# A change to a kernel

A Trainium2 kernel in raw Bass. Each change is traced through the code before it is run; then its result is given, and at the end why.

## The inputs

From the reference program:

~~~python
kernel_name = 'mk_macaron_d1_jaxref_r8_a1b366'
_drawn_inputs = setup_inputs
def setup_inputs(seed: int=0):
    np.random.seed(seed)
    _w = jnp.asarray
    def _L0_attn_setup():
        import jax, jax.numpy as jnp
        import numpy as np
        import math
        B, L, D, H = (32, 64, 512, 32)
        HD = D // H
        key = jax.random.key(seed)
        ks = jax.random.split(key, 9)
        s = 1.0 / math.sqrt(D)
        return {'x': jax.random.normal(ks[0], (B, L, D), jnp.float32), 'Wq': jax.random.normal(ks[1], (D, D), jnp.float32) * s, 'bq': jax.random.normal(ks[2], (D,), jnp.float32) * s, 'Wk': jax.random.normal(ks[3], (D, D), jnp.float32) * s, 'bk': jax.random.normal(ks[4], (D,), jnp.float32) * s, 'Wv': jax.random.normal(ks[5], (D, D), jnp.float32) * s, 'bv': jax.random.normal(ks[6], (D,), jnp.float32) * s, 'Wo': jax.random.normal(ks[7], (D, D), jnp.float32) * s, 'bo': jax.random.normal(ks[8], (D,), jnp.float32) * s}
    _L0_attn_in = _L0_attn_setup()
    def _L0_ffn_setup():
        import jax, jax.numpy as jnp
        import numpy as np
        B, T, D_IN, D_OUT = (8, 256, 512, 512)
        N_LORAS, RANK = (16, 32)
        SCALING = 1.0
        key = jax.random.key(seed)
        ks = jax.random.split(key, 8)
        std = 1.0 / D_IN ** 0.5
        x = jax.random.normal(ks[0], (B, T, D_IN), dtype=jnp.float32)
        idx = jax.random.randint(ks[1], (B,), 0, N_LORAS)
        gate = jax.nn.one_hot(idx, N_LORAS, dtype=jnp.float32)
        kernel = jax.random.normal(ks[2], (D_IN, D_OUT), dtype=jnp.float32) * std
        bias = jnp.zeros((D_OUT,), dtype=jnp.float32)
        lora_A = jax.random.normal(ks[3], (N_LORAS, RANK, D_IN), dtype=jnp.float32) * std
        lora_B = jax.random.normal(ks[4], (N_LORAS, D_OUT, RANK), dtype=jnp.float32) * 0.01
        lora_A_shared = jax.random.normal(ks[5], (RANK, D_IN), dtype=jnp.float32) * std
        lora_B_shared = jax.random.normal(ks[6], (D_OUT, RANK), dtype=jnp.float32) * 0.01
        return {'x': x, 'gate': gate, 'kernel': kernel, 'bias': bias, 'lora_A': lora_A, 'lora_B': lora_B, 'lora_A_shared': lora_A_shared, 'lora_B_shared': lora_B_shared}
    _L0_ffn_in = _L0_ffn_setup()
    _d = {'L0_attn_x': _L0_attn_in['x'], 'L0_attn_Wq': _L0_attn_in['Wq'], 'L0_attn_bq': _L0_attn_in['bq'], 'L0_attn_Wk': _L0_attn_in['Wk'], 'L0_attn_bk': _L0_attn_in['bk'], 'L0_attn_Wv': _L0_attn_in['Wv'], 'L0_attn_bv': _L0_attn_in['bv'], 'L0_attn_Wo': _L0_attn_in['Wo'], 'L0_attn_bo': _L0_attn_in['bo'], 'L0_ffn_gate': _L0_ffn_in['gate'], 'L0_ffn_kernel': _L0_ffn_in['kernel'], 'L0_ffn_bias': _L0_ffn_in['bias'], 'L0_ffn_lora_A': _L0_ffn_in['lora_A'], 'L0_ffn_lora_B': _L0_ffn_in['lora_B'], 'L0_ffn_lora_A_shared': _L0_ffn_in['lora_A_shared'], 'L0_ffn_lora_B_shared': _L0_ffn_in['lora_B_shared']}
    _x0 = _d['L0_attn_x']
    _d['L0_attn_x'] = jax.random.normal(jax.random.fold_in(jax.random.key(seed), 1), (2, 1024, 512), dtype=_x0.dtype)
    del _x0
    return _d
def setup_inputs(seed=0):
    import zlib
    import numpy as np
    out = dict(_drawn_inputs(seed))
    spreads = {'L0_ffn_bias': (0.0, 0.1)}
    factors = {'L0_attn_bq': 8.0, 'L0_attn_bk': 8.0}
    for name, (base, spread) in spreads.items():
        noise = np.random.default_rng([zlib.crc32(name.encode()), seed]).standard_normal(out[name].shape)
        drawn = base * np.exp(spread * noise) if base else spread * noise
        out[name] = jnp.asarray(drawn.astype(out[name].dtype))
    for name, factor in factors.items():
        out[name] = (out[name] * factor).astype(out[name].dtype)
    return out
~~~

## The kernel

This version passes the check below. Parts that the changes do not touch are left out, as marked.

~~~python
from contextlib import ExitStack
import concourse.bass as bass
from concourse import mybir
F32 = mybir.dt.float32
F32R = mybir.dt.float32r
BF16 = mybir.dt.bfloat16
ALU = mybir.AluOpType
ACT = mybir.ActivationFunctionType
AX = mybir.AxisListType
P = 128
D = 512
NI = D // P
HD = 16
HEADS = D // HD
TOK = 2048
SEQ = 1024
BATCH = TOK // SEQ
CH = 512
CT = CH // P
NCH = TOK // CH
GROUPS = 8
GT = TOK // GROUPS // P
GC = GROUPS // NCH
LORAS = 16
RANK = 32
LCH = LORAS * RANK // P
EPS = 1e-5
FMIN = -3.0e38
HG = 4
NG = HEADS // HG
UNITS = BATCH * NG
VC = HD + 1
PARTS = 3
TERMS = [(0, 0), (0, 1), (0, 2), (1, 0), (1, 1), (2, 0)]
KROWS = HD * len(TERMS)
SROWS = KROWS + 2
NPACK = 3
LOADS = 3 * len(TERMS) + 1
QT = SEQ // P
STEPS = [(c, kt) for c in range(2) for kt in range(CT * (c + 1))]
NS = len(STEPS)
DIAG = [s for s, (c, kt) in enumerate(STEPS) if kt >= CT * c]
PBUF = 3
class Events:
    def __init__(self, sem, step=1, ahead=0):
        self.sem, self.step, self.ahead = sem, step, ahead
    def __getitem__(self, n):
        return self.sem, (n + (self.ahead + 1)) * self.step
def give_ahead(eng, events):
    for e in events:
        if e.ahead:
            eng.sem_inc(e.sem, e.ahead * e.step)
def project(pe, psum, left, right, done=None):
# ... lines 54 to 58 left out
    if done is not None:
        last.then_inc(done, 1)
def low_rank_down(pe, psum, a_fac, x_t, g, done):
    terms = [(0, 1), (1, 0), (0, 0)]
    for n, (a, b) in enumerate(terms):
        for ic in range(NI):
            last = pe.matmul(psum, a_fac[a][:, g, ic, :, :, :].rearrange("p n s r -> p (n s r)"), x_t[b][:, ic, g * GT * P:(g + 1) * GT * P],
                             start=(n == 0 and ic == 0), stop=(n == len(terms) - 1 and ic == NI - 1))
    last.then_inc(done, 1)
def group_a_hi(act, a_fac, a_all, g, group, done):
    src = a_all[:, :, bass.ds(group, 1), :].to_broadcast([P, NI, 2, RANK])
    act.activation(a_fac[0][:, g, :, :, 0, :], src, ACT.Copy).then_inc(done, 1)
def group_a_lo(dve, a_fac, a_all, g, group, done):
    src = a_all[:, :, bass.ds(group, 1), :].to_broadcast([P, NI, 2, RANK])
    dve.tensor_tensor(a_fac[1][:, g, :, :, 0, :], src, a_fac[0][:, g, :, :, 0, :].bitcast(F32), ALU.subtract).then_inc(done, 1)
def low_rank_up(pe, psum, h_t, b_fac, group, done):
    for h in (1, 0):
        last = pe.matmul(psum, h_t, b_fac[h][:, bass.ds(group, 1), :].rearrange("p a d -> p (a d)"),
                         start=False, stop=(h == 0))
    last.then_inc(done, 1)
def build(nc, x, wqT, wkT, wvT, woT, bq, bk, bv, bo, gate, ffn_w, ffn_b, lora_a, lora_b, lora_as, lora_bs, out):
    with ExitStack() as whole:
        def dram(name, shape, dt):
            return nc.dram_tensor(name, shape, dt, kind="Internal").ap()
        def sb(name, shape, dt=F32):
            return whole.enter_context(nc.sbuf_tensor(name, shape, dt))
        b_scr = dram("b_scr", (GROUPS * RANK, D), F32)
        x1_scr = dram("x1_scr", (TOK, D), F32)
        q_scr = dram("q_scr", (PARTS, BATCH * D, SEQ), BF16)
        k_scr = dram("k_scr", (PARTS, BATCH * D, SEQ), BF16)
        v_scr = dram("v_scr", (UNITS, SEQ, HG * VC), F32)
        o_scr = dram("o_scr", (UNITS, SEQ, HG * HD), F32)
        with ExitStack() as raw:
            w_ffn_raw = raw.enter_context(nc.sbuf_tensor("w_ffn_raw", [P, NI, D], F32))
            b_raw = raw.enter_context(nc.sbuf_tensor("b_raw", [P, GROUPS, D], F32))
        w_ffn_lo = sb("w_ffn_lo", [P, NI, D], F32R)
        b_lo = sb("b_lo", [P, GROUPS, D], F32R)
        w_ffn, b_fac = [sb("w_ffn_hi", [P, NI, D], F32R), w_ffn_lo], [sb("b_hi", [P, GROUPS, D], F32R), b_lo]
        ident = sb("ident", [P, P])
        causal = sb("causal", [P, CH])
        ps = whole.enter_context(nc.psum_tensor("ps", [P, 8, 512], F32))
        small = sb("small", [P, 8])
        neg_half, eps = small[:, 0:1], small[:, 1:2]
        half_bias = sb("half_bias", [P, D])
        a_all = sb("a_all", [P, NI, GROUPS, RANK])
        a_fac = [sb(f"a_fac{h}", [P, GC, NI, 2, 2, RANK], F32R) for h in range(2)]
        shared = (ident, causal, ps, neg_half, eps, half_bias, w_ffn, a_all, a_fac, b_fac)
        stage_a(nc, shared, w_ffn_raw, b_raw, x, wqT, wkT, wvT, bq, bk, bv, bo, gate, ffn_w, ffn_b, lora_a, lora_b, lora_as, lora_bs,
                b_scr, x1_scr, q_scr, k_scr, v_scr)
        stage_b(nc, ps, ident, causal, q_scr, k_scr, v_scr, o_scr)
        stage_c(nc, shared, woT, x1_scr, o_scr, out)
def stage_a(nc, shared, w_ffn_raw, b_raw, x, wqT, wkT, wvT, bq, bk, bv, bo, gate, ffn_w, ffn_b, lora_a, lora_b, lora_as, lora_bs,
            b_scr, x1_scr, q_scr, k_scr, v_scr):
    ident, causal, ps, neg_half, eps, half_bias, w_ffn, a_all, a_fac, b_fac = shared
    with ExitStack() as ctx:
        every = []
        QKBUF = 4
        def sb(name, shape, dt=F32):
            return ctx.enter_context(nc.sbuf_tensor("a_" + name, shape, dt))
        def events(name, step=1, ahead=0):
            every.append(Events(ctx.enter_context(nc.semaphore("a_" + name)), step, ahead))
            return every[-1]
        with ExitStack() as raw:
            w_raw = [raw.enter_context(nc.sbuf_tensor(f"a_w_{n}_raw", [P, NI, D], F32)) for n in "qkv"]
            lora_ab = [raw.enter_context(nc.sbuf_tensor(f"adapters_{n}", [P, LCH, D], F32)) for n in "ab"]
        w_lo = [sb(f"w_{n}_lo", [P, NI, D], F32R) for n in "qkv"]
        w_qkv = [[sb(f"w_{n}_hi", [P, NI, D], F32R), w_lo["qkv".index(n)]] for n in "qkv"]
        x_in = sb("x_in", [P, CT, D])
        x_n = sb("x_n", [P, CT, D])
        x_t = [sb(f"x_t{h}", [P, NI, CH], F32R) for h in range(2)]
        x1 = sb("x1", [P, CT, D])
        h_t = sb("h_t", [P, GC, GT * P], F32R)
        x1_b = sb("x1_b", [P, 2, D])
        stats, moments = sb("stats", [P, 2, CT, 6]), sb("moments", [P, 2, CT, 2])
        var_eps, rstd = sb("var_eps", [P, 2, CT]), sb("rstd", [P, 2, CT])
        qk = sb("qk", [P, QKBUF, CH])
        rest = sb("rest", [P, QKBUF, CH])
        parts = sb("parts", [P, QKBUF, PARTS, CH], BF16)
        v_tile = sb("v_tile", [P, 2, HEADS, VC])
        biases = sb("biases", [P, 2, D])
        b_qk = sb("b_qk", [P, 2, NI])
# ... lines 140 to 159 left out
        v_made, v_taken = events("v_made"), events("v_taken")
        v_out = [events(f"v_out{n}", 16, 1) for n in range(2)]
        qk_made, qk_taken = events("qk_made", ahead=1), events("qk_taken", ahead=CT)
        part1, rest_ok, part2, qk_cut = events("part1"), events("rest_ok"), events("part2"), events("qk_cut", ahead=QKBUF)
        parts_out = [events(f"parts_out{n}", 16, 1) for n in range(QKBUF)]
# ... lines 165 to 170 left out
        def _(sp):
            def load_x(tile, t):
                sp.dma_start(x_in[:, t:t + 1, :], x_view[:, bass.ds(tile, 1), :]).then_inc(x_loaded[t].sem, 16)
            def load_rows(dst, src, signal):
                sp.dma_start(dst, src.rearrange("(c p) d -> p c d", p=P)).then_inc(signal.sem, 16)
            sp.dma_start(gate_rows[:, :, :], gate.rearrange("(c p) b -> p c b", p=P)).then_inc(gate_in.sem, 16)
            load_x(0, 0)
# ... lines 178 to 183 left out
            for dst, src in ((half_bias[:, :], ffn_b), (biases[:, 0, :], bv), (biases[:, 1, :], bo),
                             (b_qk[:, 0, :], bq), (b_qk[:, 1, :], bk)):
                sp.dma_start(dst, src).then_inc(params_in.sem, 16)
            load_rows(w_raw[2][:, :, :], wvT, w_loaded[2])
            for half in range(2):
                sp.wait_ge(*up_taken[half])
                sp.dma_start(b_scr[half * P:(half + 1) * P, :], x1[:, half, :]).then_inc(up_out.sem, 16)
            sp.wait_ge(*up_out[1])
            for at in (0, 2 * RANK):
                sp.dma_start(b_raw[at:at + RANK, :, :],
                             b_scr.rearrange("(b r) d -> r b d", r=RANK)).then_inc(b_loaded.sem, 16)
                sp.dma_start(b_raw[at + RANK:at + 2 * RANK, :, :],
                             lora_bs.unsqueeze(1).to_broadcast([RANK, GROUPS, D])).then_inc(b_loaded.sem, 16)
            load_rows(w_raw[0][:, :, :], wqT, w_loaded[0])
            load_rows(w_raw[1][:, :, :], wkT, w_loaded[1])
            def chunk(i, last):
                row, half = i // 2, i % 2
                for t in range(CT):
                    if not last:
                        sp.wait_ge(*ffn_taken[i * CT + t])
                        load_x((i + 1) * CT + t, t)
                    sp.wait_ge(*x1b_made[i * CT + t])
                    sp.dma_start(x1_view[:, bass.ds(i * CT + t, 1), :],
                                 x1_b[:, t % 2:t % 2 + 1, :]).then_inc(x1_out[t % 2].sem, 16)
                for t in range(CT):
                    sp.wait_ge(*v_taken[i * CT + t])
                    dst = v_scr[bass.ds(row * NG, NG), bass.ds(half * CH + t * P, P), :].rearrange("g p v -> p g v")
                    src = v_tile[:, t % 2, :, :].rearrange("p (g h) v -> p g (h v)", g=NG)
                    sp.dma_start(dst, src).then_inc(v_out[t % 2].sem, 16)
                for j in range(2 * NI):
                    scr = (q_scr, k_scr)[j // NI]
                    sp.wait_ge(*qk_cut[i * 2 * NI + j])
                    dst = scr[:, bass.ds(row * D + (j % NI) * P, P), bass.ds(half * CH, CH)].rearrange("s p n -> p s n")
                    sp.dma_start(dst, parts[:, j % QKBUF, :, :]).then_inc(parts_out[j % QKBUF].sem, 16)
            with sp.Fori(0, NCH - 1) as i:
                chunk(i, False)
            chunk(NCH - 1, True)
            for n in range(2):
                sp.wait_ge(*x1_out[n][NCH * CT // 2 - 1])
                sp.wait_ge(*v_out[n][NCH * CT // 2 - 1])
            for out in parts_out:
                sp.wait_ge(*out[NCH * 2 * NI // QKBUF - 1])
        @block.gpsimd
        def _(pool):
            give_ahead(pool, every)
            pool.memset(delta[:, :], 0.0).then_inc(zeroed.sem, 1)
            for n in range(P // RANK):
                pool.wait_ge(*zeroed[n])
                pool.affine_select(out=delta[:, :], in_=delta[:, :], compare_op=ALU.not_equal, fill=1.0,
                                   base=-n * RANK, pattern=[[-1, RANK]], channel_multiplier=1).then_inc(zeroed.sem, 1)
            pool.memset(neg_half, -0.5).then_inc(consts.sem, 1)
            pool.memset(eps, EPS).then_inc(consts.sem, 1)
            pool.memset(ident[:, :], 0.0).then_inc(consts.sem, 1)
            pool.memset(causal[:, :], 0.0).then_inc(consts.sem, 1)
            pool.wait_ge(*consts[3])
            pool.affine_select(out=ident[:, :], in_=ident[:, :], compare_op=ALU.not_equal, fill=1.0, base=0,
                               pattern=[[-1, P]], channel_multiplier=1).then_inc(consts.sem, 1)
            pool.affine_select(out=causal[:, CH - P:CH], in_=causal[:, CH - P:CH], compare_op=ALU.is_ge,
                               fill=FMIN, base=0, pattern=[[-1, P]], channel_multiplier=1).then_inc(consts.sem, 1)
            pool.memset(v_tile[:, :, :, HD:VC], 1.0).then_inc(consts.sem, 1)
            def rstd_of(ln, i, t):
                pool.wait_ge(*mom_ok[ln][i * CT + t])
                pool.tensor_tensor(var_eps[:, ln, t:t + 1], moments[:, ln, t, 1:2], eps, ALU.add).then_inc(var_ok[ln].sem, 1)
                pool.wait_ge(*var_ok[ln][i * CT + t])
                pool.tensor_tensor(rstd[:, ln, t:t + 1], var_eps[:, ln, t:t + 1], neg_half,
                                   ALU.pow).then_inc(rstd_ok[ln].sem, 1)
            def add_bias(i, t):
                pool.wait_ge(*norm_ok[0][i * CT + t])
                pool.tensor_tensor(x_in[:, t, :], x_in[:, t, :], half_bias[:, :], ALU.add).then_inc(xb_made.sem, 1)
            def store_x1(i, t):
                pool.wait_ge(*ffn_taken[i * CT + t])
                pool.wait_ge(*x1_out[t % 2][i * (CT // 2) + t // 2 - 1])
                pool.tensor_tensor(x1_b[:, t % 2, :], x1[:, t, :], biases[:, 1, :], ALU.add).then_inc(x1b_made.sem, 1)
            def chunk(i, last):
                for t in range(CT):
                    rstd_of(1, i, t)
                    if t:
                        store_x1(i, t - 1)
                store_x1(i, CT - 1)
                if not last:
                    for t in range(CT):
                        rstd_of(0, i + 1, t)
                    for t in range(CT):
                        add_bias(i + 1, t)
            for t in range(CT):
                rstd_of(0, 0, t)
            pool.wait_ge(*params_in[0])
            pool.tensor_scalar(half_bias[:, :], half_bias[:, :], 0.5, None, ALU.mult).then_inc(scaled.sem, 1)
            pool.tensor_scalar(b_qk[:, 0, :], b_qk[:, 0, :], float(HD) ** -0.5, None, ALU.mult).then_inc(scaled.sem, 1)
            pool.wait_ge(*scaled[0])
            for t in range(CT):
                add_bias(0, t)
            with pool.Fori(0, NCH - 1) as i:
                chunk(i, False)
            chunk(NCH - 1, True)
        @block.scalar
        def _(act):
            def turn_hi(i, n):
                act.wait_ge(*turned[i * 2 * CT + n])
                if n >= CT:
                    act.wait_ge(*ffn_made[i * CT + n - CT])
                at = n % CT * P
                act.activation(x_t[0][:, :, at:at + P], ps[:, 2 + n % 2, :].rearrange("p (c n) -> p c n", c=NI),
                               ACT.Copy).then_inc(t_hi.sem, 1)
            def second_part(i, j):
                act.wait_ge(*rest_ok[i * 2 * NI + j])
                act.activation(parts[:, j % QKBUF, 1, :], rest[:, j % QKBUF, :], ACT.Copy).then_inc(part2.sem, 1)
            def weights(n):
                act.wait_ge(*w_loaded[n][0])
                if n < 2:
                    for half in range(2):
                        act.wait_ge(*up_made[half])
                act.activation(w_qkv[n][0][:, :, :], w_raw[n][:, :, :], ACT.Copy).then_inc(w_hi[n].sem, 1)
            def chunk(i, first):
                act.wait_ge(*qk_made[i * 2 * NI - 1])
                for n in range(CT):
                    turn_hi(i, n)
                for g in range(GC):
                    group_a_hi(act, a_fac, a_all, g, i * GC + g, a_hi.sem)
                for g in range(GC):
                    act.wait_ge(*h_made[i * GC + g])
                    act.wait_ge(*ffn_made[i * CT - 1])
                    act.activation(h_t[:, g, :], ps[:, g, 0:GT * P], ACT.Copy).then_inc(h_hi.sem, 1)
                if first:
                    act.wait_ge(*b_loaded[0])
                for g in range(GC):
                    group = bass.ds(i * GC + g, 1)
                    act.activation(b_fac[0][:, group, :], b_raw[:, group, :], ACT.Copy).then_inc(b_hi.sem, 1)
                if first:
                    weights(2)
                turn_hi(i, CT)
                turn_hi(i, CT + 1)
                if first:
                    weights(0)
                turn_hi(i, CT + 2)
                turn_hi(i, CT + 3)
                if first:
                    weights(1)
                    act.wait_ge(*scaled[1])
                for j in range(2 * NI):
                    kq, n = j // NI, i * 2 * NI + j
                    act.wait_ge(*qk_made[n])
                    act.wait_ge(*qk_cut[n - QKBUF])
                    act.activation(qk[:, j % QKBUF, :], ps[:, 4 + j % 4, :], ACT.Identity,
                                   bias=b_qk[:, kq, j % NI:j % NI + 1],
                                   scale=(float(HD) ** -0.5, 1.0)[kq]).then_inc(qk_taken.sem, 1)
                    if j:
                        second_part(i, j - 1)
                    act.wait_ge(*qk_taken[n])
                    act.wait_ge(*parts_out[j % QKBUF][i * (2 * NI // QKBUF) + j // QKBUF - 1])
                    act.activation(parts[:, j % QKBUF, 0, :], qk[:, j % QKBUF, :], ACT.Copy).then_inc(part1.sem, 1)
                second_part(i, 2 * NI - 1)
            act.wait_ge(*as_loaded[0])
# ... lines 337 to 351 left out
        def _(dve):
            def norm(ln, i, t, rows):
                dve.bn_stats(stats[:, ln, t, :], rows).then_inc(st_ok[ln].sem, 1)
                dve.wait_ge(*st_ok[ln][i * CT + t])
                dve.sem_inc(waited.sem, 1)
                dve.bn_aggr(moments[:, ln, t, :], stats[:, ln, t, :]).then_inc(mom_ok[ln].sem, 1)
            def norm_out(ln, i, t, rows):
                dve.wait_ge(*rstd_ok[ln][i * CT + t])
                dve.tensor_scalar(x_n[:, t, :], rows, moments[:, ln, t, 0:1], rstd[:, ln, t:t + 1],
                                  ALU.subtract, ALU.mult).then_inc(norm_ok[ln].sem, 1)
            def turn_lo(i, n):
                dve.wait_ge(*t_hi[i * 2 * CT + n])
                at = n % CT * P
                dve.tensor_tensor(x_t[1][:, :, at:at + P], ps[:, 2 + n % 2, :].rearrange("p (c n) -> p c n", c=NI),
                                  x_t[0][:, :, at:at + P].bitcast(F32), ALU.subtract).then_inc(t_cut.sem, 1)
            def lo_part(pair, raw, *at):
                return dve.tensor_tensor(pair[1][at], raw[at], pair[0][at].bitcast(F32), ALU.subtract)
            def weights(n):
                dve.wait_ge(*w_hi[n][0])
                lo_part(w_qkv[n], w_raw[n], slice(None), slice(None), slice(None)).then_inc(w_cut[n].sem, 1)
            def third_part(i, j):
                dve.wait_ge(*part2[i * 2 * NI + j])
# ... lines 374 to 383 left out
            def v_sum(i, t):
                dve.wait_ge(*v_made[i * CT + t])
                dve.wait_ge(*v_out[t % 2][i * (CT // 2) + t // 2 - 1])
                dve.tensor_tensor(v_tile[:, t % 2, :, 0:HD], ps[:, 4 + t, :].rearrange("p (h d) -> p h d", h=HEADS),
                                  biases[:, 0, :].rearrange("p (h d) -> p h d", h=HEADS), ALU.add).then_inc(v_taken.sem, 1)
            def chunk(i, first, last):
                for t in range(CT):
                    turn_lo(i, t)
# ... lines 392 to 398 left out
                for g in range(GC):
                    dve.wait_ge(*b_hi[i * GC + g])
                    lo_part(b_fac, b_raw, slice(None), bass.ds(i * GC + g, 1), slice(None)).then_inc(b_cut.sem, 1)
                if first:
                    weights(2)
# ... lines 404 to 451 left out
            for ic in range(NI):
                dve.wait_ge(*wf_hi[ic])
                lo_part(w_ffn, w_ffn_raw, slice(None), ic, slice(None)).then_inc(wf_cut.sem, 1)
            for half in range(2):
                dve.wait_ge(*up_made[half])
# ... lines 457 to 465 left out
        def _(pe):
            def turn(i, n):
# ... lines 468 to 472 left out
                mm.then_inc(turned.sem, 1)
            def rows(t):
                return lambda h, ic: x_t[h][:, ic, t * P:(t + 1) * P]
            def ffn_base(i, t):
# ... lines 477 to 512 left out
            def chunk(i):
                turn(i, 0)
                turn(i, 1)
                ffn_base(i, 0)
                turn(i, 2)
                turn(i, 3)
                ffn_base(i, 1)
                down(i, 0)
                down(i, 1)
                ffn_base(i, 2)
                up(i, 0)
                up(i, 1)
                ffn_base(i, 3)
                up(i, 2)
                up(i, 3)
                turn(i, CT)
                turn(i, CT + 1)
                v_rows(i, 0)
                turn(i, CT + 2)
                v_rows(i, 1)
                turn(i, CT + 3)
                v_rows(i, 2)
                v_rows(i, 3)
                for j in range(2 * NI):
                    at = j % NI * P
                    if j < CT:
                        pe.wait_ge(*v_taken[i * CT + j])
                    else:
                        pe.wait_ge(*qk_taken[i * 2 * NI + j - CT])
                    pe.wait_ge(*w_cut[j // NI][0])
                    project(pe, ps[:, 4 + j % 4, :], lambda h, ic: w_qkv[j // NI][h][:, ic, at:at + P],
                            lambda h, ic: x_t[h][:, ic, :], qk_made.sem)
            with pe.Fori(0, NCH) as i:
                chunk(i)
def score_jobs():
    first = [("max", 0, h, q, 0, (q + 1) * P) for q in range(CT) for h in range(HG)]
    second = []
    for q in range(CT):
        for h in range(HG):
            second += [("max", 1, h, q, 0, CH), ("max", 1, h, q, CH, (q + 1) * P)]
    return first, second
def stage_b(nc, ps, ident, causal, q_scr, k_scr, v_scr, o_scr):
    with ExitStack() as ctx:
        every = []
        def sb(name, shape, dt=F32):
            return ctx.enter_context(nc.sbuf_tensor("b_" + name, shape, dt))
        def events(name, step=1, ahead=0):
            every.append(Events(ctx.enter_context(nc.semaphore("b_" + name)), step, ahead))
            return every[-1]
        S_BANK, O_BANK, RING, NRING = 0, 4, 5, 3
        AHEAD = 2
        q_pack = [sb(f"q_pack{n}", [SROWS, 2, HG, CH], BF16) for n in range(NPACK)]
        k_pack = [sb(f"k_pack{n}", [SROWS, HG, SEQ], BF16) for n in range(NPACK)]
        v_pack = [sb(f"v_pack{n}", [P, QT, HG * VC]) for n in range(NPACK)]
        probs = sb("probs", [P, PBUF, HG, CH])
        top = sb("top", [P, 4, HG * CT])
        neg_top = sb("neg_top", [HG * CT, 2, 2, P], BF16)
        o_t = sb("o_t", [P, 2, CH])
        inv = sb("inv", [P, 2, HG * CT])
        o_rows = sb("o_rows", [P, 2, HG * CT, HD])
        def width(s):
            c, kt = STEPS[s]
            return CH - max(0, kt - CT * c) * P
        first, second = score_jobs()
        ring_start = first + [("turn", 0)] + second
        J0 = len(ring_start)
# ... lines 579 to 593 left out
        OUT_LAG = 0
        by_step = jobs_by_step()
        ring = sum(by_step, [])
        J = len(ring)
        tail = [[("turn", 1)] if s == 0 else [("out", 0)] if s == CT + OUT_LAG else [("out", 1)] if s == NS - 1 else []
                for s in range(NS)]
        EMPTY = (20, 36)
        slot = [n + sum(n >= e for e in EMPTY) for n in range(J)]
        SLOTS = J + len(EMPTY)
        SHIFT = -J0 % NRING
        assert SLOTS % NRING == 0
        def bank(n):
            return RING + slot[n] % NRING
        def earlier(n):
            s = slot[n]
            while True:
                s -= NRING
                if s < 0:
                    return slot.index(s + SLOTS) - J
                if s in slot:
                    return slot.index(s)
        def ring_of(more):
            return ring if more else sum(tail, [])
        loaded = [events(f"loaded{n}", 16 * LOADS) for n in range(NPACK)]
        ones_ok = events("ones_ok", NPACK * 2 + 1)
        ring_made, ring_taken = events("ring_made"), events("ring_taken", ahead=NRING)
        top_ok, neg_hi = events("top_ok"), events("neg_hi")
        neg_in = [events(f"neg_in{c}", 32, 1) for c in range(2)]
        s_made, s_taken = events("s_made"), events("s_taken", ahead=2)
        masked = events("masked")
        pv_made = events("pv_made", ahead=PBUF)
        o_taken = events("o_taken", ahead=1)
        inv_ok = events("inv_ok")
        o_out = [events(f"o_out{c}", 16, 1) for c in range(2)]
        waited = events("waited")
        block = ctx.enter_context(nc.Block())
        TRIPLES = (UNITS - 2) // NPACK
        def over_units(eng, unit):
            with eng.Fori(0, TRIPLES) as i:
                for r in range(NPACK):
                    unit(i * NPACK + r, r, i, True, True)
            for u in range(TRIPLES * NPACK, UNITS):
                unit(u, u % NPACK, u // NPACK, u + 1 < UNITS, u + 2 < UNITS)
        @block.sync
        def _(sp):
            def load(u, r):
                rows = HG * HD
                for n, (q_part, k_part) in enumerate(TERMS):
                    at = slice(n * HD, (n + 1) * HD)
                    for c in range(2):
                        src = q_scr[q_part, bass.ds(u * rows, rows), c * CH:(c + 1) * CH].rearrange("(h d) n -> d h n", h=HG)
                        sp.dma_start(q_pack[r][at, c, :, :], src).then_inc(loaded[r].sem, 16)
                    src = k_scr[k_part, bass.ds(u * rows, rows), :].rearrange("(h d) n -> d h n", h=HG)
                    sp.dma_start(k_pack[r][at, :, :], src).then_inc(loaded[r].sem, 16)
                src = v_scr[bass.ds(u, 1), :, :].rearrange("a (t p) v -> p (a t) v", p=P)
                sp.dma_start(v_pack[r][:, :, :], src).then_inc(loaded[r].sem, 16)
            def neg_rows(u, r, c, taken):
                sp.wait_ge(*taken)
                for part in range(2):
                    sp.dma_start(q_pack[r][KROWS + part:KROWS + part + 1, c, :, :].rearrange("a h n -> a (h n)"),
                                 neg_top[:, c, part, :]).then_inc(neg_in[c].sem, 16)
            def store(u, c, taken):
                sp.wait_ge(*taken)
                dst = o_scr[bass.ds(u, 1), c * CH:(c + 1) * CH, :].rearrange("a (t p) v -> p (a t) v", p=P)
                sp.dma_start(dst, o_rows[:, c, :, :].rearrange("p (t h) d -> p t (h d)", t=CT)).then_inc(o_out[c].sem, 16)
            def unit(u, r, i, more, more2):
                neg_rows(u, r, 1, ring_taken[u * J + (J0 + ring.index(("turn", 1)))])
                if more2:
                    sp.wait_ge(*pv_made[u * NS - 1])
                    load(u + 2, (r + 2) % NPACK)
                outs = [n for n, job in enumerate(ring_of(more)) if job[0] == "out"]
                store(u, 0, ring_taken[u * J + (J0 + outs[0])])
                if more:
                    neg_rows(u + 1, (r + 1) % NPACK, 0, ring_taken[u * J + (J0 + ring.index(("turn", 0)))])
                store(u, 1, ring_taken[u * J + (J0 + outs[1])])
            load(0, 0)
            load(1, 1)
            neg_rows(0, 0, 0, ring_taken[len(first)])
            over_units(sp, unit)
            for c in range(2):
                sp.wait_ge(*o_out[c][UNITS - 1])
        @block.gpsimd
        def _(pool):
            give_ahead(pool, every)
            for n in range(NPACK):
                pool.memset(k_pack[n][KROWS:SROWS, :, :], 1.0).then_inc(ones_ok.sem, 1)
            def unit(u, r, i, more, more2):
                for s in DIAG:
                    pool.wait_ge(*s_taken[u * 2 * NS + 2 * s + 1])
                    pool.sem_inc(waited.sem, 1)
                    block_ = probs[:, s % PBUF, :, 0:P]
                    pool.affine_select(out=block_, in_=block_, compare_op=ALU.is_ge, fill=0.0, base=0,
                                       pattern=[[0, HG], [1, P]], channel_multiplier=-1).then_inc(masked.sem, 1)
            with pool.Fori(0, UNITS) as u:
                unit(u, None, None, None, None)
        @block.scalar
        def _(act):
            def exps(u, s):
                c, kt = STEPS[s]
                width = CH - max(0, kt - CT * c) * P
                act.wait_ge(*pv_made[u * NS + s - PBUF])
                for half in range(2):
                    act.wait_ge(*s_made[u * 2 * NS + 2 * s + half])
                    act.activation(probs[:, s % PBUF, 2 * half:2 * half + 2, 0:width],
                                   ps[:, S_BANK + 2 * half:S_BANK + 2 * half + 2, 0:width], ACT.Exp).then_inc(s_taken.sem, 1)
            def take_out(u, c):
                last = [n for n, (cc, _) in enumerate(STEPS) if cc == c][-1]
                act.wait_ge(*pv_made[u * NS + last])
                act.activation(o_t[:, c, :], ps[:, O_BANK, :], ACT.Copy).then_inc(o_taken.sem, 1)
            def unit(u, more):
                for s in range(1, NS):
                    exps(u, s)
                    if s == CT:
                        take_out(u, 0)
                if more:
                    exps(u + 1, 0)
                take_out(u, 1)
            act.wait_ge(*ones_ok[0])
            exps(0, 0)
            with act.Fori(0, UNITS - 1) as u:
                unit(u, True)
            unit(UNITS - 1, False)
        @block.vector
        def _(dve):
            dve.memset(ps[:, O_BANK, :], 0.0).then_inc(ones_ok.sem, 1)
            for n in range(NPACK):
                dve.memset(q_pack[n][KROWS:SROWS, :, :, :], 0.0).then_inc(ones_ok.sem, 1)
            def job(what, n, n_bank, u):
                dve.wait_ge(*ring_made[n])
                if what[0] == "max":
                    _, c, h, q, a, w = what
                    at = h * CT + q
                    if a == 0 and w == CH and c == 1:
                        dve.tensor_reduce(top[:, 1, at:at + 1], ps[:, n_bank, :], AX.X, ALU.max).then_inc(ring_taken.sem, 1)
                    else:
                        dve.sem_inc(waited.sem, 1)
                        dve.tensor_tensor_reduce(ps[:, n_bank, 0:w], ps[:, n_bank, 0:w], causal[:, CH - w:CH], 1.0, FMIN,
                                                 ALU.add, ALU.max, top[:, 2 * c, at:at + 1]).then_inc(ring_taken.sem, 1)
                elif what[0] == "turn":
                    c = what[1]
                    dve.wait_ge(*neg_in[c][(u + (1 - c)) - 1])
                    dve.tensor_scalar(neg_top[:, c, 0, :], ps[0:HG * CT, n_bank, 0:P], -1.0, None,
                                      ALU.mult).then_inc(neg_hi.sem, 1)
                    dve.wait_ge(*neg_hi[u * 2 + (2 - c)])
                    dve.scalar_tensor_tensor(out=neg_top[:, c, 1, :], in0=ps[0:HG * CT, n_bank, 0:P], scalar=-1.0,
                                             in1=neg_top[:, c, 0, :], op0=ALU.mult,
                                             op1=ALU.subtract).then_inc(ring_taken.sem, 1)
                else:
                    c = what[1]
                    banks = ps[:, n_bank, :].rearrange("p (n v) -> p n v", v=32)
                    dve.reciprocal(inv[:, c, :].unsqueeze(2), banks[:, :, HD:VC]).then_inc(inv_ok.sem, 1)
                    dve.wait_ge(*inv_ok[u * 2 + c])
                    dve.wait_ge(*o_out[c][u - 1])
                    dve.tensor_tensor(o_rows[:, c, :, :], banks[:, :, 0:HD],
                                      inv[:, c, :].unsqueeze(2).to_broadcast([P, HG * CT, HD]),
                                      ALU.mult).then_inc(ring_taken.sem, 1)
            def join_top(u, n):
                dve.wait_ge(*ring_taken[n])
                dve.tensor_tensor(top[:, 3, :], top[:, 1, :], top[:, 2, :], ALU.max).then_inc(top_ok.sem, 1)
            for n, what in enumerate(ring_start):
                job(what, n, RING + (n + SHIFT) % NRING, -1)
            join_top(0, J0 - 1)
            def unit(u, r, i, more, more2):
                for n, what in enumerate(ring_of(more)):
                    job(what, u * J + (J0 + n), bank(n), u)
                    if what == second[-1]:
                        join_top(u + 1, u * J + (J0 + n))
            with dve.Fori(0, UNITS - 1) as u:
                unit(u, None, None, True, True)
            unit(UNITS - 1, None, None, False, False)
        @block.tensor
        def _(pe):
            def job(what, n, n_bank, free, r, u, half0):
                pe.wait_ge(*ring_taken[free])
                if what[0] == "max":
                    _, c, h, q, a, w = what
                    mm = pe.matmul(ps[:, n_bank, 0:w], q_pack[r][0:KROWS, c, h, q * P:(q + 1) * P], k_pack[r][0:KROWS, h, a:a + w],
                                   start=True, stop=True)
                elif what[0] == "turn":
                    c = what[1]
                    if c == 0:
                        pe.wait_ge(*ring_taken[half0])
                    else:
                        pe.wait_ge(*top_ok[u])
                    mm = pe.transpose(ps[0:HG * CT, n_bank, 0:P], top[:, 3 * c, :], ident[:, :])
                else:
                    c = what[1]
                    pe.wait_ge(*o_taken[u * 2 + c])
                    for q in range(CT):
                        mm = pe.transpose(ps[:, n_bank, q * P:(q + 1) * P], o_t[:, c, q * P:(q + 1) * P], ident[:, :])
                mm.then_inc(ring_made.sem, 1)
            def scores(u, r, s, half):
                c, kt = STEPS[s]
                skip = max(0, kt - CT * c) * P
                if half == 0 and (s == 0 or STEPS[s - 1][0] != c):
                    pe.wait_ge(*neg_in[c][u])
                pe.wait_ge(*s_taken[u * 2 * NS + 2 * s + half - 2])
                for h in range(2 * half, 2 * half + 2):
                    mm = pe.matmul(ps[:, S_BANK + h, 0:CH - skip], k_pack[r][:, h, kt * P:(kt + 1) * P],
                                   q_pack[r][:, c, h, skip:CH], start=True, stop=True)
                mm.then_inc(s_made.sem, 1)
            def values(u, r, s):
                c, kt = STEPS[s]
                skip = max(0, kt - CT * c) * P
                if s in DIAG:
                    pe.wait_ge(*masked[u * len(DIAG) + DIAG.index(s)])
                else:
                    pe.wait_ge(*s_taken[u * 2 * NS + 2 * s + 1])
                if kt == 0:
                    pe.wait_ge(*o_taken[u * 2 + c - 1])
                for h in range(HG):
                    mm = pe.matmul(ps[32 * h:32 * h + VC, O_BANK, skip:CH], v_pack[r][:, kt, h * VC:(h + 1) * VC],
                                   probs[:, s % PBUF, h, 0:CH - skip], start=(kt == 0),
                                   stop=(kt == CT * (c + 1) - 1))
                mm.then_inc(pv_made.sem, 1)
            pe.wait_ge(*ones_ok[0])
            pe.wait_ge(*loaded[0][0])
            for n, what in enumerate(ring_start):
                job(what, n, RING + (n + SHIFT) % NRING, n - NRING, 0, -1, len(first) - 1)
            for s in range(AHEAD):
                scores(0, 0, s, 0)
                scores(0, 0, s, 1)
            def unit(u, r, i, more, more2):
                if more:
                    nr, ni = (r + 1) % NPACK, i + (r + 1) // NPACK
                    pe.wait_ge(*loaded[nr][ni])
                n = 0
                for s in range(NS):
                    jobs = (by_step if more else tail)[s]
                    for place in range(3):
                        if place != 1 and s + AHEAD < NS:
                            scores(u, r, s + AHEAD, place // 2)
                        elif place != 1 and more:
                            scores(u + 1, (r + 1) % NPACK, s + AHEAD - NS, place // 2)
                        elif place == 1:
                            values(u, r, s)
# ... lines 830 to 834 left out
def stage_c(nc, shared, woT, x1_scr, o_scr, out):
    ident, causal, ps, neg_half, eps, half_bias, w_ffn, a_all, a_fac, b_fac = shared
    with ExitStack() as ctx:
        every = []
        def sb(name, shape, dt=F32):
            return ctx.enter_context(nc.sbuf_tensor("c_" + name, shape, dt))
        def events(name, step=1, ahead=0):
            every.append(Events(ctx.enter_context(nc.semaphore("c_" + name)), step, ahead))
            return every[-1]
# ... lines 844 to 870 left out
        def _(sp):
            def load(i, row, half):
                for t in range(CT):
                    src = o_scr[bass.ds(row * NG, NG), bass.ds(half * CH + t * P, P), :].rearrange("g p v -> p g v")
                    sp.dma_start(o_in[:, t, :].rearrange("p (g v) -> p g v", g=NG), src).then_inc(o_loaded.sem, 16)
            load(0, 0, 0)
            sp.dma_start(w_in[:, :, :], woT.rearrange("(c p) d -> p c d", p=P)).then_inc(w_loaded.sem, 16)
            sp.dma_start(x1_in[:, :, :], x1_view[:, 0:CT, :]).then_inc(x1_loaded.sem, 16)
            def chunk(i, last):
                if not last:
                    sp.wait_ge(*turned[i * 2 * CT + CT - 1])
                    load(i + 1, (i + 1) // 2, (i + 1) % 2)
                    sp.wait_ge(*proj_taken[i * CT + CT - 1])
                    sp.dma_start(x1_in[:, :, :], x1_view[:, bass.ds((i + 1) * CT, CT), :]).then_inc(x1_loaded.sem, 16)
                for t in range(CT):
                    sp.wait_ge(*ffn_taken[i * CT + t])
                    sp.dma_start(out_view[:, bass.ds(i * CT + t, 1), :], y[:, t % 2:t % 2 + 1, :]).then_inc(y_out[t % 2].sem, 16)
            with sp.Fori(0, NCH - 1) as i:
                chunk(i, False)
            chunk(NCH - 1, True)
            for n in range(2):
                sp.wait_ge(*y_out[n][NCH * CT // 2 - 1])
        @block.gpsimd
        def _(pool):
            give_ahead(pool, every)
            with pool.Fori(0, NCH) as i:
                for t in range(CT):
                    pool.wait_ge(*mom_ok[i * CT + t])
                    pool.tensor_tensor(var_eps[:, t:t + 1], moments[:, t, 1:2], eps, ALU.add).then_inc(var_ok.sem, 1)
                    pool.wait_ge(*var_ok[i * CT + t])
                    pool.tensor_tensor(rstd[:, t:t + 1], var_eps[:, t:t + 1], neg_half, ALU.pow).then_inc(rstd_ok.sem, 1)
                    pool.wait_ge(*ffn_taken[i * CT + t - CT])
                    pool.tensor_tensor(x2_b[:, t, :], x2[:, t, :], half_bias[:, :], ALU.add).then_inc(x2b_made.sem, 1)
        @block.scalar
        def _(act):
            act.wait_ge(*w_loaded[0])
            act.activation(w_out[0][:, :, :], w_in[:, :, :], ACT.Copy).then_inc(w_hi.sem, 1)
            def turn_hi(i, n):
                act.wait_ge(*turned[i * 2 * CT + n])
                at = n % CT * P
                act.activation(x_t[n // CT][0][:, :, at:at + P], ps[:, 2 + n % 2, :].rearrange("p (c n) -> p c n", c=NI),
                               ACT.Copy).then_inc(t_hi.sem, 1)
            with act.Fori(0, NCH) as i:
                act.wait_ge(*proj_made[i * CT - 1])
                act.wait_ge(*ffn_made[i * CT - 1])
                for n in range(CT):
                    turn_hi(i, n)
                for g in range(GC):
                    group_a_hi(act, a_fac, a_all, g, i * GC + g, a_hi.sem)
                for n in range(CT, 2 * CT):
                    turn_hi(i, n)
                for g in range(GC):
                    act.wait_ge(*h_made[i * GC + g])
                    act.activation(h_t[:, g, :], ps[:, g, 0:GT * P], ACT.Copy).then_inc(h_hi.sem, 1)
        @block.vector
        def _(dve):
            def turn_lo(i, n):
                dve.wait_ge(*t_hi[i * 2 * CT + n])
                at = n % CT * P
                dve.tensor_tensor(x_t[n // CT][1][:, :, at:at + P], ps[:, 2 + n % 2, :].rearrange("p (c n) -> p c n", c=NI),
                                  x_t[n // CT][0][:, :, at:at + P].bitcast(F32), ALU.subtract).then_inc(t_cut.sem, 1)
            def take_ffn(i, t):
                dve.wait_ge(*ffn_made[i * CT + t])
# ... lines 934 to 1017 left out
def kernel(L0_attn_x, L0_attn_Wq, L0_attn_bq, L0_attn_Wk, L0_attn_bk, L0_attn_Wv, L0_attn_bv, L0_attn_Wo,
# ... lines 1019 to 1022 left out
    from concourse.bass_utils import run_bass_kernel_spmd
    def rows(v):
        return np.broadcast_to(np.asarray(v)[None, :], (P, D))
    shape = np.asarray(L0_attn_x).shape
# ... lines 1027 to 1046 left out
    args = [nc.dram_tensor(n, a.shape, mybir.dt.from_np(a.dtype), kind="ExternalInput").ap()
            for n, a in arrays.items()]
    out = nc.dram_tensor("out", (TOK, D), F32, kind="ExternalOutput").ap()
# ... lines 1050 to 1053 left out
~~~

## The check

Each version is built for the chip and then run in the instruction-level simulator with its race detector on. The run must end, and the outputs must be finite and agree with the reference within bounds. A version can fail by a data race, a semaphore race, a deadlock, NaN or inf, wrong values, a read of memory that it has not written, or a refusal by the build. The simulator fills memory that was never written with NaN and refuses most reads of bytes that still belong to an earlier tile. The race detector takes semaphore waits and drains, with what follows from them, as order. Queue order serves between TensorE's matmuls and transposes, except in the row-tile case below; on another engine it does not order a compute instruction's write after an earlier compute instruction's read, whatever the distance. It also counts as data races, when nothing orders them, two engines on one PSUM bank and 32-partition quadrant, reads included; two matmuls from different row tiles of one tiling mode into one bank and quadrant; and two Pool instructions in which different Q7 cores both read or both write the same 16 partitions, the cores being counted from each operand's start partition. A wait on an engine's compute instruction covers its earlier compute instructions. Most reads of SBUF or PSUM bytes last written under another tensor's name are refused, padding included.

## Change 1, to the kernel above

~~~diff
--- before.py
+++ after.py
@@ -76,6 +76,23 @@
         last = pe.matmul(psum, h_t, b_fac[h][:, bass.ds(group, 1), :].rearrange("p a d -> p (a d)"),
                          start=False, stop=(h == 0))
     last.then_inc(done, 1)
+def unit_pack(nc, ctx, name, n):
+    def sb(what, shape, dt):
+        return ctx.enter_context(nc.sbuf_tensor(f"{name}_{what}_pack{n}", shape, dt))
+    return (sb("q", [SROWS, 2, HG, CH], BF16), sb("k", [SROWS, HG, SEQ], BF16), sb("v", [P, QT, HG * VC], F32))
+def unit_loads(u, pack, q_scr, k_scr, v_scr):
+    q_pack, k_pack, v_pack = pack
+    rows = HG * HD
+    loads = []
+    for n, (q_part, k_part) in enumerate(TERMS):
+        at = slice(n * HD, (n + 1) * HD)
+        for c in range(2):
+            src = q_scr[q_part, bass.ds(u * rows, rows), c * CH:(c + 1) * CH].rearrange("(h d) n -> d h n", h=HG)
+            loads.append((q_pack[at, c, :, :], src))
+        src = k_scr[k_part, bass.ds(u * rows, rows), :].rearrange("(h d) n -> d h n", h=HG)
+        loads.append((k_pack[at, :, :], src))
+    src = v_scr[bass.ds(u, 1), :, :].rearrange("a (t p) v -> p (a t) v", p=P)
+    return loads + [(v_pack[:, :, :], src)]
 def build(nc, x, wqT, wkT, wvT, woT, bq, bk, bv, bo, gate, ffn_w, ffn_b, lora_a, lora_b, lora_as, lora_bs, out):
     with ExitStack() as whole:
         def dram(name, shape, dt):
@@ -102,13 +119,16 @@
         half_bias = sb("half_bias", [P, D])
         a_all = sb("a_all", [P, NI, GROUPS, RANK])
         a_fac = [sb(f"a_fac{h}", [P, GC, NI, 2, 2, RANK], F32R) for h in range(2)]
+        with ExitStack() as early:
+            pack0 = unit_pack(nc, early, "early", 0)
+        loaded0 = Events(whole.enter_context(nc.semaphore("loaded0")), 16 * LOADS)
         shared = (ident, causal, ps, neg_half, eps, half_bias, w_ffn, a_all, a_fac, b_fac)
         stage_a(nc, shared, w_ffn_raw, b_raw, x, wqT, wkT, wvT, bq, bk, bv, bo, gate, ffn_w, ffn_b, lora_a, lora_b, lora_as, lora_bs,
-                b_scr, x1_scr, q_scr, k_scr, v_scr)
-        stage_b(nc, ps, ident, causal, q_scr, k_scr, v_scr, o_scr)
+                b_scr, x1_scr, q_scr, k_scr, v_scr, pack0, loaded0)
+        stage_b(nc, ps, ident, causal, q_scr, k_scr, v_scr, o_scr, pack0, loaded0)
         stage_c(nc, shared, woT, x1_scr, o_scr, out)
 def stage_a(nc, shared, w_ffn_raw, b_raw, x, wqT, wkT, wvT, bq, bk, bv, bo, gate, ffn_w, ffn_b, lora_a, lora_b, lora_as, lora_bs,
-            b_scr, x1_scr, q_scr, k_scr, v_scr):
+            b_scr, x1_scr, q_scr, k_scr, v_scr, pack0, loaded0):
     ident, causal, ps, neg_half, eps, half_bias, w_ffn, a_all, a_fac, b_fac = shared
     with ExitStack() as ctx:
         every = []
@@ -119,10 +139,13 @@
             every.append(Events(ctx.enter_context(nc.semaphore("a_" + name)), step, ahead))
             return every[-1]
         with ExitStack() as raw:
-            w_raw = [raw.enter_context(nc.sbuf_tensor(f"a_w_{n}_raw", [P, NI, D], F32)) for n in "qkv"]
+            w_v_raw = raw.enter_context(nc.sbuf_tensor("a_w_v_raw", [P, NI, D], F32))
+        w_v = [sb(f"w_v_{s}", [P, NI, D], F32R) for s in ("lo", "hi")][::-1]
+        with ExitStack() as raw:
+            w_raw = [raw.enter_context(nc.sbuf_tensor(f"a_w_{n}_raw", [P, NI, D], F32)) for n in "qk"] + [w_v_raw]
             lora_ab = [raw.enter_context(nc.sbuf_tensor(f"adapters_{n}", [P, LCH, D], F32)) for n in "ab"]
-        w_lo = [sb(f"w_{n}_lo", [P, NI, D], F32R) for n in "qkv"]
-        w_qkv = [[sb(f"w_{n}_hi", [P, NI, D], F32R), w_lo["qkv".index(n)]] for n in "qkv"]
+        w_lo = [sb(f"w_{n}_lo", [P, NI, D], F32R) for n in "qk"]
+        w_qkv = [[sb(f"w_{n}_hi", [P, NI, D], F32R), w_lo["qk".index(n)]] for n in "qk"] + [w_v]
         x_in = sb("x_in", [P, CT, D])
         x_n = sb("x_n", [P, CT, D])
         x_t = [sb(f"x_t{h}", [P, NI, CH], F32R) for h in range(2)]
@@ -210,11 +233,20 @@
                     dst = v_scr[bass.ds(row * NG, NG), bass.ds(half * CH + t * P, P), :].rearrange("g p v -> p g v")
                     src = v_tile[:, t % 2, :, :].rearrange("p (g h) v -> p g (h v)", g=NG)
                     sp.dma_start(dst, src).then_inc(v_out[t % 2].sem, 16)
+                if last:
+                    early = unit_loads(0, pack0, q_scr, k_scr, v_scr)
+                    for n in range(2):
+                        sp.wait_ge(*v_out[n][NCH // BATCH * CT // 2 - 1])
+                    for out in parts_out:
+                        sp.wait_ge(*out[NCH // BATCH * 2 * NI // QKBUF - 1])
                 for j in range(2 * NI):
                     scr = (q_scr, k_scr)[j // NI]
                     sp.wait_ge(*qk_cut[i * 2 * NI + j])
                     dst = scr[:, bass.ds(row * D + (j % NI) * P, P), bass.ds(half * CH, CH)].rearrange("s p n -> p s n")
                     sp.dma_start(dst, parts[:, j % QKBUF, :, :]).then_inc(parts_out[j % QKBUF].sem, 16)
+                    if last:
+                        for dst, src in early[3 * j:3 * j + 3]:
+                            sp.dma_start(dst, src).then_inc(loaded0.sem, 16)
             with sp.Fori(0, NCH - 1) as i:
                 chunk(i, False)
             chunk(NCH - 1, True)
@@ -551,7 +583,7 @@
         for h in range(HG):
             second += [("max", 1, h, q, 0, CH), ("max", 1, h, q, CH, (q + 1) * P)]
     return first, second
-def stage_b(nc, ps, ident, causal, q_scr, k_scr, v_scr, o_scr):
+def stage_b(nc, ps, ident, causal, q_scr, k_scr, v_scr, o_scr, pack0, loaded0):
     with ExitStack() as ctx:
         every = []
         def sb(name, shape, dt=F32):
@@ -561,9 +593,9 @@
             return every[-1]
         S_BANK, O_BANK, RING, NRING = 0, 4, 5, 3
         AHEAD = 2
-        q_pack = [sb(f"q_pack{n}", [SROWS, 2, HG, CH], BF16) for n in range(NPACK)]
-        k_pack = [sb(f"k_pack{n}", [SROWS, HG, SEQ], BF16) for n in range(NPACK)]
-        v_pack = [sb(f"v_pack{n}", [P, QT, HG * VC]) for n in range(NPACK)]
+        unit_pack(nc, ctx, "place_of", 0)
+        packs = [pack0] + [unit_pack(nc, ctx, "b", n) for n in range(1, NPACK)]
+        q_pack, k_pack, v_pack = zip(*packs)
         probs = sb("probs", [P, PBUF, HG, CH])
         top = sb("top", [P, 4, HG * CT])
         neg_top = sb("neg_top", [HG * CT, 2, 2, P], BF16)
@@ -614,8 +646,8 @@
                     return slot.index(s)
         def ring_of(more):
             return ring if more else sum(tail, [])
-        loaded = [events(f"loaded{n}", 16 * LOADS) for n in range(NPACK)]
-        ones_ok = events("ones_ok", NPACK * 2 + 1)
+        loaded = [loaded0] + [events(f"loaded{n}", 16 * LOADS) for n in range(1, NPACK)]
+        ones_ok = events("ones_ok", NPACK + 1)
         ring_made, ring_taken = events("ring_made"), events("ring_taken", ahead=NRING)
         top_ok, neg_hi = events("top_ok"), events("neg_hi")
         neg_in = [events(f"neg_in{c}", 32, 1) for c in range(2)]
@@ -637,16 +669,8 @@
         @block.sync
         def _(sp):
             def load(u, r):
-                rows = HG * HD
-                for n, (q_part, k_part) in enumerate(TERMS):
-                    at = slice(n * HD, (n + 1) * HD)
-                    for c in range(2):
-                        src = q_scr[q_part, bass.ds(u * rows, rows), c * CH:(c + 1) * CH].rearrange("(h d) n -> d h n", h=HG)
-                        sp.dma_start(q_pack[r][at, c, :, :], src).then_inc(loaded[r].sem, 16)
-                    src = k_scr[k_part, bass.ds(u * rows, rows), :].rearrange("(h d) n -> d h n", h=HG)
-                    sp.dma_start(k_pack[r][at, :, :], src).then_inc(loaded[r].sem, 16)
-                src = v_scr[bass.ds(u, 1), :, :].rearrange("a (t p) v -> p (a t) v", p=P)
-                sp.dma_start(v_pack[r][:, :, :], src).then_inc(loaded[r].sem, 16)
+                for dst, src in unit_loads(u, packs[r], q_scr, k_scr, v_scr):
+                    sp.dma_start(dst, src).then_inc(loaded[r].sem, 16)
             def neg_rows(u, r, c, taken):
                 sp.wait_ge(*taken)
                 for part in range(2):
@@ -666,7 +690,6 @@
                 if more:
                     neg_rows(u + 1, (r + 1) % NPACK, 0, ring_taken[u * J + (J0 + ring.index(("turn", 0)))])
                 store(u, 1, ring_taken[u * J + (J0 + outs[1])])
-            load(0, 0)
             load(1, 1)
             neg_rows(0, 0, 0, ring_taken[len(first)])
             over_units(sp, unit)
@@ -708,7 +731,6 @@
                 if more:
                     exps(u + 1, 0)
                 take_out(u, 1)
-            act.wait_ge(*ones_ok[0])
             exps(0, 0)
             with act.Fori(0, UNITS - 1) as u:
                 unit(u, True)
@@ -716,8 +738,6 @@
         @block.vector
         def _(dve):
             dve.memset(ps[:, O_BANK, :], 0.0).then_inc(ones_ok.sem, 1)
-            for n in range(NPACK):
-                dve.memset(q_pack[n][KROWS:SROWS, :, :, :], 0.0).then_inc(ones_ok.sem, 1)
             def job(what, n, n_bank, u):
                 dve.wait_ge(*ring_made[n])
                 if what[0] == "max":
@@ -806,10 +826,10 @@
                                    probs[:, s % PBUF, h, 0:CH - skip], start=(kt == 0),
                                    stop=(kt == CT * (c + 1) - 1))
                 mm.then_inc(pv_made.sem, 1)
-            pe.wait_ge(*ones_ok[0])
             pe.wait_ge(*loaded[0][0])
             for n, what in enumerate(ring_start):
                 job(what, n, RING + (n + SHIFT) % NRING, n - NRING, 0, -1, len(first) - 1)
+            pe.wait_ge(*ones_ok[0])
             for s in range(AHEAD):
                 scores(0, 0, s, 0)
                 scores(0, 0, s, 1)
~~~

### Trace

1. The hunks, in order.
 - `unit_pack` and `unit_loads` are new helpers: three SBUF tensors, and the list of 19 (destination, source) pairs.
 - `build` allocates `pack0` in a closed `early` stack, adds semaphore `loaded0` (step 16·LOADS), and passes both on.
 - `stage_a` reorders the `w_v` raw/lo/hi tensors in front of those of q and k.
 - SP's last chunk gains waits on `v_out` and `parts_out`, plus the loads of unit 0.
 - `stage_b` reserves `place_of`, takes `packs = [pack0] + ...`, uses `loaded0`, and sets the step of `ones_ok` to NPACK+1.
 - `load` uses the helper; `load(0, 0)` is removed.
 - ACT's `ones_ok` wait is removed, as are DVE's memsets of the q rows. PE's `ones_ok` wait moves behind `ring_start`.

2. Layout, relative to base B after `a_fac`. `early_q_pack0` is 2·4·512·2 = 8192 bytes at 0. `early_k_pack0` is 4·1024·2 = 8192 at 8192. `early_v_pack0` is 8·68·4 = 2176 at 16384, so it ends at 18560. The stack closes, so stage_a starts again at B, the same reuse that `w_ffn_raw` and `w_ffn_lo` rest on. `w_v_raw` is at 0, `w_v_lo` at 0, `w_v_hi` at 8192. Raw q is then at 16384, raw k at 24576, adapters a at 32768, adapters b at 40960. `w_q_lo` is at 16384, `w_k_lo` at 24576, `w_q_hi` at 32768, `w_k_hi` at 40960. The end is 49152, as before (six tensors of 8192).

3. Does the new order break an overlay? Each lo still lies exactly over its raw tensor, with `lo_part` reading and writing the same addresses. The q and k hi tensors still lie over the adapters, and `weights` has `if n < 2:` waiting on `up_made` for exactly those two. `w_v_hi` now lies at 8192, over no adapter and no raw tensor, so n = 2 needs no such wait. `[::-1]` gives [hi, lo], matching `w_qkv[n][0]` as hi and `pair[1]` as lo. `w_raw` is q, k, v, so index 2 is still v. This closes.

4. Who still uses bytes 0..16384 when the early loads start? They start at j = 0 of chunk 3, after SP has waited on `v_taken[i * CT + t]` for all t, that is 12 to 15. `v_sum` waits for `v_made`, PE's signal after each row block's v projection. `v_rows` itself is left out, but `chunk` places all four v_rows before the q/k projections. DVE's writes of `w_v_lo` and reads of `w_v_hi` precede its `v_taken`; ACT's write of hi is behind `w_hi`. The wait on `v_taken[15]` covers earlier DVE instructions, and through `v_made` PE's earlier ones. No race is seen on `w_v`.

5. Who uses bytes 16384..18560? These belong to `w_q_lo`. The list has 18 q/k entries and one v entry. `early[3*j:3*j+3]` gives three loads each for j = 0..5, `early[18:21]` is the one v load at j = 6, and j = 7 gives none. Total 19 = LOADS. The v load follows the wait `qk_cut[24 + 6]`. That needs projection j = 6 of chunk 3 drained, and PE's q projections j = 0..3 came earlier in its in-order stream. Projections 4..7 read `w_k_lo` and `w_k_hi`, at 24576 and 40960. Closed by that wait.

6. Is the DRAM source complete? Unit 0 reads rows 0..63 of `q_scr` and `k_scr` over both halves, and units 0 of `v_scr`: batch 0, chunks 0 and 1. `v_out[n][NCH // BATCH * CT // 2 - 1]` has index 2·4//2−1 = 3, value (3+2)·16 = 80. The ahead amount gives 16; two stores per chunk and parity over two chunks give 64. `parts_out[n][2·8//4−1]` is index 3 too, again 80, with two stores per chunk on each. All four semaphores are waited on.

7. Could 80 be reached by the increments of a later store? The Trainium skill's DMA page warns that two DMAs in flight on one semaphore can fill each other's count. For `v_out`, DVE waits for `v_out[t % 2][i * (CT // 2) + t // 2 - 1]` before refilling the tile; chunk 2 with t = 0 waits for index 3, so the fifth store is issued only after 80. For `parts_out`, ACT waits at i = 2, j = 0 for index 2·2+0−1 = 3 before writing part 0, and SP's store needs the following `qk_cut`. At most one is in flight per semaphore. The later stores in chunks 2 and 3 write row 1, rows 512 and up and units 8 and up, disjoint from the source. No semaphore or DRAM race.

8. Does the address in stage_b agree? After stage_a's context closes, `unit_pack(nc, ctx, "place_of", 0)` is the first SBUF allocation, at B, with the same shapes and order, so bytes 0..18560 are reserved and packs 1 and 2 follow. Nothing writes under a `place_of` name. PE reads `early_q` rows 0..95, written by DMA under that name for both c; `early_k` rows 96:98 are memset by Pool as `k_pack[0]`; v is fully loaded. Stage_b's total size is unchanged.

9. The early loads are not waited on in stage_a. Do they meet anything in stage_b? PE waits `loaded[0][0]` = 304 = 19·16 before its first max job. Pool's memset and the `neg_rows` DMA touch partitions 96..97 of q and k, and the q and k loads touch 0..95, disjoint; the v load writes another tensor. `loaded0` lives in `whole` and has no ahead amount, so its absence from `every` drops nothing. `load(3, 0)` adds the second 304 only after `pv_made[1 * NS - 1]`, which lies past PE's first wait. Count and order hold.

10. Are q rows 96..97 read without the memset? Max jobs read `0:KROWS`. `scores` reads all 98, but first waits `neg_in[c][u]` at s = 0 and at c's change. For u = 0, c = 0: (0+2)·32 = 64 = ahead 32 + two DMAs of 16. Each row gets 16·128 = 2048 elements = HG·CH, so both rows of that c are complete. For c = 1, the `neg_rows(u, r, 1, ...)` call fills them before `neg_in[1][u]`. Packs 1 and 2 get the same treatment. The memset values are never needed.

11. `ones_ok`: three Pool memsets plus DVE's O_BANK memset = 4 = NPACK+1. The remaining waiter is PE, before `scores`, so k rows 96..97 are ordered. PE's ring jobs now run beside DVE's memset of bank 4, but they write banks 5..7, so no bank is shared. ACT's first read is behind `s_made`, produced by PE after `ones_ok`; `pv_made[-3]` needs 1 of the 3 given ahead. O_BANK is written by PE after the wait and read by ACT after `pv_made`. No hazard, no cycle.

12. Operands: the DMAs are the same patterns as the removed `load`, now with u = 0 as before. `zip(*packs)` yields tuples that are only indexed. The inner `out`, `dst` and `src` are locals, reassigned before use. In stage_a SP's new waits are only on events of stores already issued, so they bring no deadlock.

13. Weighing: no fault was met. The riskiest new access is the v load into `w_q_lo` bytes during the last chunk, closed by `sp.wait_ge(*qk_cut[i * 2 * NI + j])` at j = 6, next to the q/k loads over `w_v`, closed by the `v_taken` waits. What remains is the left-out text and the allocator giving `place_of` the same base. The forecast is a pass.

Verdict before the run: it passes the check (chance of passing: 88 in 100).

### Result

The version passed the check.

## Why change 1 passed

A near version read memory that it had not written, or went out of bounds:

~~~text
RuntimeError: Attempt to read data for sbuf tensor b_q_pack0 (id: 54) accessed memory that's potentially conflicting with
  - early_q_pack0 (line 81, 
~~~

From that version to this one (the hunks that bear on the fault; 5 others are left out):

~~~diff
--- before.py
+++ after.py
@@ -125,5 +126,5 @@
         stage_a(nc, shared, w_ffn_raw, b_raw, x, wqT, wkT, wvT, bq, bk, bv, bo, gate, ffn_w, ffn_b, lora_a, lora_b, lora_as, lora_bs,
                 b_scr, x1_scr, q_scr, k_scr, v_scr, pack0, loaded0)
-        stage_b(nc, ps, ident, causal, q_scr, k_scr, v_scr, o_scr, loaded0)
+        stage_b(nc, ps, ident, causal, q_scr, k_scr, v_scr, o_scr, pack0, loaded0)
         stage_c(nc, shared, woT, x1_scr, o_scr, out)
 def stage_a(nc, shared, w_ffn_raw, b_raw, x, wqT, wkT, wvT, bq, bk, bv, bo, gate, ffn_w, ffn_b, lora_a, lora_b, lora_as, lora_bs,
@@ -581,5 +584,5 @@
             second += [("max", 1, h, q, 0, CH), ("max", 1, h, q, CH, (q + 1) * P)]
     return first, second
-def stage_b(nc, ps, ident, causal, q_scr, k_scr, v_scr, o_scr, loaded0):
+def stage_b(nc, ps, ident, causal, q_scr, k_scr, v_scr, o_scr, pack0, loaded0):
     with ExitStack() as ctx:
         every = []
@@ -591,5 +594,6 @@
         S_BANK, O_BANK, RING, NRING = 0, 4, 5, 3
         AHEAD = 2
-        packs = [unit_pack(nc, ctx, "b", n) for n in range(NPACK)]
+        unit_pack(nc, ctx, "place_of", 0)
+        packs = [pack0] + [unit_pack(nc, ctx, "b", n) for n in range(1, NPACK)]
         q_pack, k_pack, v_pack = zip(*packs)
         probs = sb("probs", [P, PBUF, HG, CH])
~~~

Unit 0 is loaded during stage_a but read in stage_b, so the easiest break is the name. `early_q_pack0` and its two companions are allocated in a stack that closes before stage_a, and their bytes are reused. Stage_b must read those bytes under the writing name while holding the space against its own tensors. `packs = [pack0] + ...` does the first, and `unit_pack(nc, ctx, "place_of", 0)` does the second: same shapes, same order, first allocation in the context, so bytes 0 to 18560 past the base are reserved and nothing is written as `place_of`.

The near version loaded `pack0` but built `packs` from "b" for every n and did not pass `pack0` to stage_b. Its message names a read of `b_q_pack0` over data of `early_q_pack0`. The reader is likely the first "max" matmul; the message does not name it. The rule, that most reads of SBUF or PSUM bytes last written under another tensor's name are refused, comes from the check's text, and the message shows it for this read.

The loads themselves are safe. `w_v` bytes are free after the `v_taken` waits. The v load into `w_q_lo` bytes follows `qk_cut` at j = 6. The DRAM halves are complete at 80 on each `v_out` and `parts_out` semaphore, and 19 loads give the 304 that PE waits for.

The trace in hindsight. The forecast was right. Step 8 decided it: it asked whose name the bytes carry and found PE reading `early_q` with nothing written as `place_of`, the point on which the near version failed. Steps 4, 5 and 7 close the real overlap and ordering risks, and their recounts hold: loads three per j for j = 0 to 5 and one at j = 6, 80 for the waits. Step 4 leans partly on the left-out `v_rows`. The doubt left in step 13, whether `place_of` gets the same base, is settled for this checker by the pass; a chip run is not run.

To carry over. When a load is moved ahead into a stage whose tensors share its bytes, check that the later stage reads through the same tensor handles that the load wrote, that their space stays reserved there, and that each old user of those bytes is waited for.
